# A change to a kernel

A Trainium2 kernel in raw Bass. Each change is traced through the code before it is run; then its result is given, and at the end why.

## The inputs

From the reference program:

~~~python
kernel_name = 'mk_recurrent_d1_jaxref_r8_1e2448'
~~~

The reference program's inputs, by name, type and shape:

~~~text
L0_attn_hidden_states: float32 [2, 512, 512]
L0_attn_in_proj_w: float32 [18560, 512]
L0_attn_conv_w: float32 [10240, 1, 4]
L0_attn_conv_b: float32 [10240]
L0_attn_dt_bias: float32 [128]
L0_attn_D: float32 [128]
L0_attn_norm_w: float32 [8192]
L0_attn_out_proj_w: float32 [512, 8192]
L0_ffn_w1: int32 [5504, 64]
L0_ffn_s1: float32 [11008]
L0_ffn_w2: int32 [5504, 64]
L0_ffn_s2: float32 [11008]
L0_ffn_w3: int32 [5504, 64]
L0_ffn_s3: float32 [11008]
~~~

## The kernel

This version passes the check below. Parts that the changes do not touch are left out, as marked.

~~~python
from contextlib import ExitStack
import concourse.bass as bass
from concourse import mybir
ALU = mybir.AluOpType
ACT = mybir.ActivationFunctionType
F32 = mybir.dt.float32
R32 = mybir.dt.float32r
I32 = mybir.dt.int32
P = 128
SEQS, SEQ, DIM = 2, 512, 512
KT = DIM // P
HEADS, HD = 128, 64
GROUPS, CHUNK = 8, 128
INTER = HEADS * HD
GCH = INTER // GROUPS
HALF = GCH // 2
GH = HEADS // GROUPS
NC = SEQ // CHUNK
TT = SEQS * SEQ // P
CONVS = GCH // P + 2
TILES = GCH // P
BODIES = SEQS * GROUPS
NQ = 4
Q_DT, Q_DEC, Q_CS, Q_CD = range(NQ)
EPS = 1e-5
# ... lines 26 to 29 left out
X_POS = [0, 2, 4, 5, 6, 7, 8, 9]
BC_POS = [1, 3]
class Body:
    def __init__(self, n, seq, group):
        self.n, self.seq, self.group = n, seq, group
    def plus(self, d):
        m = self.seq + d
        if m == self.seq:
            return self
        return Body(self.n + d, m % SEQS, self.group + m // SEQS if m // SEQS else self.group)
    def exists(self):
        return not isinstance(self.n, int) or 0 <= self.n < BODIES
    def is_number(self, n):
        return isinstance(self.n, int) and self.n == n
def at(body, k, d):
    k += d
    return body.plus(k // TILES), k % TILES
def wait(eng, sem, count):
    if isinstance(count, int) and count <= 0:
        return
# ... lines 50 to 68 stand in the diff
def gate_piece(body, k):
    if body.seq == 1 and k >= 2:
        group, pos = body.group + 1, k - 2
    elif body.seq == 0 and k < 2:
        group, pos = body.group, k + 6
# ... lines 74 to 78 left out
def bc_piece(body, k):
    nx = body.plus(1)
    return [(nx, k // 2 - 1)] if k in (2, 4) and nx.exists() else []
def split_mm(pe, dst, terms):
    for i, (a_hi, a_lo, b_hi, b_lo) in enumerate(terms):
        pe.matmul(dst, a_hi, b_hi, start=(i == 0), stop=False)
        pe.matmul(dst, a_hi, b_lo, start=False, stop=False)
# ... lines 86 to 100 stand in the diff
        def sem(name):
            return ctx.enter_context(nc.semaphore(name))
        def alloc(stack, name, shape, dt=F32):
            return stack.enter_context(nc.sbuf_tensor(name, [P] + shape, dt))
        ident = alloc(ctx, "ident", [P])
        mask = alloc(ctx, "mask", [P])
        xn_hi = alloc(ctx, "xn_hi", [KT, SEQS * SEQ], R32)
        xn_lo = alloc(ctx, "xn_lo", [KT, SEQS * SEQ], R32)
        main = ExitStack()
# ... lines 110 to 118 left out
        cw = alloc(main, "cw", [2, CONVS, 5])
        gate_hi = [alloc(main, f"gate_hi{h}", [KT, HALF], R32) for h in range(2)]
        gate_lo = [alloc(main, f"gate_lo{h}", [KT, HALF], R32) for h in range(2)]
        c_t = alloc(main, "c_t", [2, SEQ])
        nw_all = alloc(main, "nw_all", [GROUPS, TILES])
        dc_all = alloc(main, "dc_all", [GROUPS, TILES])
        nw = alloc(main, "nw", [2, TILES])
        dc = alloc(main, "dc", [2, TILES])
        xt = alloc(main, "xt", [4, SEQ])
# ... lines 128 to 134 stand in the diff
        neg_half = alloc(main, "neg_half", [8])
        one = alloc(main, "one", [1])
        pre = ExitStack()
        x_in = alloc(pre, "x_in", [TT, DIM])
        stage = alloc(pre, "stage", [NQ, GROUPS, TILES, 2 * NC])
        wdt_raw = alloc(pre, "wdt_raw", [KT, P])
        wdt_hi = alloc(pre, "wdt_hi", [KT, P], R32)
        qt = [alloc(pre, f"qt{q}", [TT, CHUNK]) for q in range(NQ)]
        soft = alloc(pre, "soft", [TT, CHUNK])
        ecs = alloc(pre, "ecs", [TT, CHUNK])
# ... lines 145 to 151 left out
        ones = alloc(pre, "ones", [CHUNK])
        pre.close()
        wout_hi, wout_lo = [], []
        for h in range(2):
            wout_hi.append(alloc(main, f"wout_hi{h}", [4, DIM], R32))
            wout_lo.append(alloc(main, f"wout_lo{h}", [4, DIM], R32))
            if h == 0:
# ... lines 159 to 169 stand in the diff
        main.close()
        q_raw = [alloc(ctx, f"q_raw{i}", [DIM], I32) for i in range(3)]
# ... lines 172 to 174 left out
        up_hi = [[alloc(ctx, f"up_hi{i}{k}", [KT, P], R32) for k in range(2)] for i in range(2)]
        up_lo = [[alloc(ctx, f"up_lo{i}{k}", [KT, P], R32) for k in range(2)] for i in range(2)]
# ... lines 177 to 182 left out
        bank = [ctx.enter_context(nc.psum_tensor(f"bank{i}", [P, 512], F32)) for i in range(8)]
        ps_a, ps_g, ps_x, ps_y = bank[0:4]
        ps_o = bank[4:8]
# ... lines 186 to 205 left out
        cs_out = sem("cs_out")
        e_out = sem("e_out")
        hp_out = sem("hp_out")
        init_p = sem("init_p")
        rawx_in = [sem(f"rawx_in{i}") for i in range(2)]
        rawb_in = sem("rawb_in")
# ... lines 212 to 218 stand in the diff
        par_done = sem("par_done")
        xp_done, bp_done = sem("xp_done"), sem("bp_done")
        tap0_x, tap0_b = sem("tap0_x"), sem("tap0_b")
        taps_x, taps_b = sem("taps_x"), sem("taps_b")
        xs_done, bs_done = sem("xs_done"), sem("bs_done")
        gate_done = sem("gate_done")
        gev_done = sem("gev_done")
# ... lines 226 to 228 left out
        ss_mm, rs_done, rv_done = sem("ss_mm"), sem("rs_done"), sem("rv_done")
        tx_done = sem("tx_done")
        xdt_done, xw_done = sem("xdt_done"), sem("xw_done")
        min_done, exp_done, sc_done = sem("min_done"), sem("exp_done"), sem("sc_done")
        yd_done, yo_done = sem("yd_done"), sem("yo_done")
        st_mm, st0_done, st1_done, st_done = sem("st_mm"), sem("st0_done"), sem("st1_done"), sem("st_done")
        y1_done, t0_done, add_done, yg_done = sem("y1_done"), sem("t0_done"), sem("add_done"), sem("yg_done")
        hi_done, lo_done, sq_done, sqa_done = sem("hi_done"), sem("lo_done"), sem("sq_done"), sem("sqa_done")
        o_done = sem("o_done")
        zero_done = sem("zero_done")
        acc_done = sem("acc_done")
# ... lines 240 to 252 left out
        g_done = sem("g_done")
        r1_done = sem("r1_done")
# ... lines 255 to 260 stand in the diff
        def store_out(sp, t):
            sp.wait_ge(r2_done, t + 1)
            sp.dma_start(out_t[t], fh[:, t % 2, :]).then_inc(o_out[t % 2], 16)
        @block.sync
        def _(sp):
            for t in range(TT):
# ... lines 267 to 277 left out
            def step(body, k):
                for bd, i in bc_piece(body, k + 1):
                    wait(sp, wlo_b, 2 * bd.n + i)
                    sp.dma_start(raw_b[:, :], w_conv[bd.group, BC_POS[i]]).then_inc(rawb_in, 16)
                bx, kx = at(body, k, 5)
                if bx.exists():
                    if kx > 0:
                        wait(sp, wlo_x, TILES * bx.n + kx - 1)
                    sp.dma_start(raw_x[:, kx % 2, :], w_conv[bx.group, X_POS[kx]]).then_inc(rawx_in[kx % 2], 16)
                nx = body.plus(1)
                if k == 3 and nx.exists() and body.exists():
# ... lines 289 to 307 stand in the diff
                    wait(sp, wlo_o, TILES * group + pos)
                    sp.dma_start(raw_o[:, :], w_out[group, pos]).then_inc(rawo_in, 16)
# ... lines 310 to 325 stand in the diff
                    wait(sp, flo_done[i], m)
                    v = [t[:, :].rearrange("p (k j) -> p k j", k=KT)[:, :, 0:m_rows] for t in (q_raw[i], q_s[i])]
                    sp.dma_start(v[0], wq[:, :, bass.ds(m * P, m_rows)]).then_inc(q_in[i], 16)
                    sp.dma_start(v[1], ws[:, :, bass.ds(m * P, m_rows)]).then_inc(q_in[i], 16)
            def load_down(m, m_rows):
                wait(sp, flo_done[2], m)
# ... lines 332 to 338 stand in the diff
                    sp.dma_start(shl[:, :], shifts[0]).then_inc(sh_in, 16)
                    sp.dma_start(shr[:, :], shifts[1]).then_inc(sh_in, 16)
            over_bodies(sp, step, ahead)
            load_up(1, P)
            sp.wait_ge(acc_done, NC * BODIES)
            sp.dma_start(mamba_d[NC:TT].rearrange("t p d -> p t d"), acc[:, NC:TT, :]).then_inc(mamba_out, 16)
# ... lines 345 to 363 left out
        def _(pe):
# ... lines 365 to 374 left out
            def step(body, k):
# ... lines 376 to 383 left out
                bd, kx = at(body, k, 3)
                if bd.exists():
# ... lines 386 to 389 left out
                    split_mm(pe, ps_a[:, :], [
                        (conv_hi[kx % 2][:, q, :], conv_lo[kx % 2][:, q, :], xn_hi[:, q, t], xn_lo[:, q, t])
                        for q in range(KT)]).then_inc(xp_done, 1)
                if body.exists():
                    wait(pe, t0_done, n)
                    pe.wait_ge(xdt_done, n + 1)
                    pe.wait_ge(sc_done, n + 1)
# ... lines 397 to 403 stand in the diff
                    if k == 0:
                        pe.wait_ge(bt_done, body.n + 1)
                    fp32_chunks(ps_x, lambda c: b_tok[:, c, :], lambda c: xw[:, c * P:(c + 1) * P], range(NC - 1)
                                ).then_inc(st_mm, 1)
                bd, kg = at(body, k, 2)
                if bd.exists():
                    m = TILES * bd.n + kg
                    pe.wait_ge(wlo_g, 8 * bd.group + 4 * (kg // 4) + 4)
# ... lines 412 to 418 stand in the diff
                    if k == 6 and nx.is_number(0):
                        pe.wait_ge(taps_b, 6)
                    if k == 7 and nx.exists():
                        pe.wait_ge(gm_done, nx.n + 1)
                    t = slice(bd.seq * SEQ, (bd.seq + 1) * SEQ)
                    o = slice(kg % 4 * P, kg % 4 * P + P)
# ... lines 425 to 450 stand in the diff
                    if k == 4 and nx.is_number(0):
                        pe.wait_ge(taps_b, 3)
                    project_bc(nx, k - 3)
                if k == 6 and nx.exists():
                    wait(pe, gev_done, TILES * body.n + k + 3)
                    pe.wait_ge(bs_done, 2 * nx.n + 2)
                    fp32_chunks(ps_g, lambda c: b_t[:, c * P:(c + 1) * P],
                                lambda c: c_t[:, nx.seq, c * P:(c + 1) * P], range(NC)).then_inc(gm_mm, 1)
                if k == 7 and nx.exists():
                    wait(pe, gev_done, TILES * body.n + k + 3)
                    for c in range(NC):
                        mm = pe.transpose(ps_g[:, c * P:(c + 1) * P], b_t[:, c * P:(c + 1) * P], ident[:, :])
                    mm.then_inc(bt_mm, 1)
                bd, k1 = at(body, k, 1)
# ... lines 465 to 492 left out
            for b in range(SEQS):
# ... lines 494 to 496 left out
                for q in range(NQ):
                    wait(pe, qt_ev, NQ * (b - 1) + q + 1)
                    for c in range(NC):
                        mm = pe.transpose(qt_bank[q][:, c * P:(c + 1) * P], qt[q][:, NC * b + c, :], ident[:, :])
                    mm.then_inc(qt_tr, 1)
            step(FILL, 7)
            def up(m, k, rows, b, i):
                t = slice(b * SEQ, (b + 1) * SEQ)
                pe.wait_ge(flo_done[i], m + 1)
                wait(pe, fm_done, 2 * m - 2 + b)
                mm = split_mm(pe, bank[4 * k + 2 * b + i][0:rows, :], [
                    (up_hi[i][k][:, kk, 0:rows], up_lo[i][k][:, kk, 0:rows], xn_hi[:, kk, t], xn_lo[:, kk, t])
                    for kk in range(KT)])
# ... lines 510 to 522 stand in the diff
            pe.wait_ge(acc_done, NC * BODIES)
            def tile(m, k, rows):
                for b in range(SEQS):
                    for i in range(2):
                        up(m, k, rows, b, i)
# ... lines 528 to 544 left out
        def _(act):
            def weights(body, k):
                bd, kx = at(body, k, 4)
# ... lines 548 to 558 left out
                for group, pos in gate_piece(body, k):
                    act.wait_ge(rawg_in, 16 * (8 * group + pos + 1))
                    wait(act, gate_done, 2 * TILES * (group - 1) + TILES + (4 if pos < 4 else 8))
                    act.activation(gate_hi[pos // 4][:, pos % 4, :], raw_g[:, :], ACT.Copy).then_inc(whi_g, 1)
                for group, pos in out_piece(body, k):
                    act.wait_ge(rawo_in, 16 * (TILES * group + pos + 1))
# ... lines 565 to 586 stand in the diff
                    if k1 == 0:
# ... lines 588 to 594 stand in the diff
                m = TILES * bd.n + kg
                act.wait_ge(gev_done, m + 1)
                act.activation(gate[:, kg % 4, :], gate[:, kg % 4, :], ACT.Silu).then_inc(gs_done, 1)
            def silu_x(bd, kx):
                m = TILES * bd.n + kx
                act.wait_ge(taps_x, 3 * m + 3)
                wait(act, y1_done, m - 3)
                act.activation(xt[:, kx % 4, :], z[:, kx % 2, :], ACT.Silu).then_inc(xs_done, 1)
# ... lines 603 to 608 stand in the diff
                    pos = X_POS[kx]
                    act.wait_ge(xp_done, m + 1)
                    wait(act, xs_done, m - 1)
                    act.activation(z[:, kx % 2, :], ps_a[:, :], ACT.Identity, scale=cw[:, bd.seq, pos, 3:4],
                                   bias=cw[:, bd.seq, pos, 4:5]).then_inc(tap0_x, 1)
# ... lines 614 to 621 stand in the diff
                        wait(act, sqa_done, (TILES - 1) * pv.n)
                    else:
                        wait(act, sqa_done, (TILES - 1) * pv.n + kp - 1)
                    act.activation((sq_sum if kp == 0 else sq)[:, :], yt[:, kp % 2, :], ACT.Square,
                                   scale=GCH ** -0.5).then_inc(sq_done, 1)
                if k % 2 == 0:
# ... lines 628 to 631 left out
                    bd, kx = at(body, k, 2)
# ... lines 633 to 652 left out
            def step(body, k):
                work_a(body, k)
                weights(body, k)
                work_b(body, k)
# ... lines 657 to 664 left out
            half = [slice(NC * b, NC * (b + 1)) for b in range(SEQS)]
            for b in range(SEQS):
                act.wait_ge(dtp_done, b + 1)
                act.activation(qt[Q_DEC][:, half[b], :].rearrange("p c l -> p (c l)"), bank[4 + b][:, :],
                               ACT.Abs, bias=heads[:, 0:1]).then_inc(pa, 1)
            for b in range(SEQS):
                act.wait_ge(pa, b + 1)
                act.activation(soft[:, half[b], :], qt[Q_DEC][:, half[b], :], ACT.Exp, scale=-1.0).then_inc(pa, 1)
            for b in range(SEQS):
                act.wait_ge(pa, SEQS + b + 1)
# ... lines 675 to 687 stand in the diff
                    step(FILL, 6)
# ... lines 689 to 695 stand in the diff
                act.dma_start(hp_d[b], stage[:, :, :, :, :]).then_inc(hp_out, 16)
            step(FILL, 7)
            def unpack(m, k, rows, parts):
                for i in parts:
                    act.wait_ge(val_done[i], m + 1)
                    if i < 2:
                        wait(act, up_done, 2 * m - 2)
                        act.activation(up_hi[i][k][:, :, 0:rows],
                                       q_s[i][:, :].rearrange("p (k j) -> p k j", k=KT)[:, :, 0:rows],
                                       ACT.Copy).then_inc(fhi_done[i], 1)
# ... lines 706 to 717 stand in the diff
            unpack(0, 0, P, DOWN)
# ... lines 719 to 735 left out
        def _(dve):
            def taps(bd, pos, zi, src, ready, done, i):
                dve.wait_ge(ready, i + 1)
                for d in range(1, 4):
                    if d > 1:
                        dve.wait_ge(done, 3 * i + d - 1)
                    dve.scalar_tensor_tensor(z[:, zi, d:SEQ], src[:, 0:SEQ - d], cw[:, bd.seq, pos, 3 - d:4 - d],
                                             z[:, zi, d:SEQ], ALU.mult, ALU.add).then_inc(done, 1)
            def step(body, k):
                n = TILES * body.n + k
# ... lines 746 to 755 stand in the diff
                        dve.wait_ge(dc_done, 2)
                    wait(dve, tap0_x, TILES * (nx.n - 1))
                    wait(dve, taps_b, 6 * (nx.n - 1))
                    wait(dve, taps_x, 3 * TILES * (nx.n - 1))
                    wait(dve, lo_done, TILES * (nx.n - 1))
                    dve.tensor_copy(cw[:, nx.seq, :, :], cw_all[:, nx.group, :, :]).then_inc(par_done, 1)
                    dve.tensor_copy(nw[:, nx.seq, :], nw_all[:, nx.group, :]).then_inc(par_done, 1)
                    dve.tensor_copy(dc[:, nx.seq, :], dc_all[:, nx.group, :]).then_inc(par_done, 1)
                if body.exists():
                    dve.wait_ge(tx_done, n + 1)
                    if k == 0:
# ... lines 767 to 796 stand in the diff
                    wait(dve, acc_done, NC * before.n)
                    for c in range(NC):
# ... lines 799 to 816 stand in the diff
                    wait(dve, sq_done, n - 1)
# ... lines 818 to 828 stand in the diff
                    dve.tensor_copy(state[:, 0, :], ps_x[:, 0:P]).then_inc(st0_done, 1)
                    for c in range(1, NC - 1):
                        dve.wait_ge((st0_done, st1_done)[c - 1], n + 1 if c == 1 else 2 * n + 2)
# ... lines 832 to 849 stand in the diff
                    dve.bn_stats(bn[:, t, :], x_in[:, t, :]).then_inc(bn_done, 1)
# ... lines 851 to 916 left out
            def unpack(m, k, rows, parts):
                for i in parts:
                    dve.wait_ge(q_in[i], 32 * (m + 1))
                    if i < 2:
                        cols = [t[:, :].rearrange("p (k j) -> p k j", k=KT)[:, :, 0:rows] for t in (q_raw[i], q_s[i])]
                        dve.tensor_scalar(cols[0][0:64], cols[0][0:64], 4, None,
                                          ALU.arith_shift_right).then_inc(nib_done[i], 1)
                        dve.tensor_scalar(cols[0][64:128], cols[0][64:128], 28, 28, ALU.logical_shift_left,
                                          ALU.arith_shift_right).then_inc(nib_done[i], 1)
                    else:
                        cols = [q_raw[i][0:rows, :], q_s[i][0:rows, :]]
                        if isinstance(m, int) and m == 0:
                            dve.wait_ge(sh_in, 32)
                        dve.tensor_tensor(cols[0], cols[0], shl[0:rows, :], ALU.logical_shift_left).then_inc(nib_done[i], 1)
                        dve.wait_ge(nib_done[i], 2 * m + 1)
                        dve.tensor_tensor(cols[0], cols[0], shr[0:rows, :], ALU.arith_shift_right).then_inc(nib_done[i], 1)
                for i in parts:
                    cols = ([t[:, :].rearrange("p (k j) -> p k j", k=KT)[:, :, 0:rows] for t in (q_raw[i], q_s[i])]
                            if i < 2 else [q_raw[i][0:rows, :], q_s[i][0:rows, :]])
# ... lines 936 to 943 stand in the diff
            def hidden(m, k, rows):
                for b in range(SEQS):
                    dve.wait_ge(fs_done, 2 * m + b + 1)
                    wait(dve, hlo_done, 2 * m + b - 1)
                    dve.tensor_tensor(fh[0:rows, b, :], bank[4 * k + 2 * b + 1][0:rows, :], fa[0:rows, b, :],
                                      ALU.mult).then_inc(fm_done, 1)
# ... lines 950 to 955 left out
        def _(pool):
            pool.memset(neg_half[:, :], -0.5).then_inc(init_p, 1)
            pool.memset(one[:, :], 1.0).then_inc(init_p, 1)
            for b in range(SEQS):
                t = slice(NC * b, NC * b + NC)
                pool.wait_ge(bn_done, 2 * NC * (b + 1))
                pool.tensor_scalar(ln_r[:, t], mv[:, t, 1], EPS, None, ALU.add).then_inc(lnr_done, 1)
# ... lines 963 to 966 left out
            def step(body, k):
# ... lines 968 to 982 stand in the diff
                                       ).then_inc(yg_done, 1)
                bd, kx = at(body, k, 4)
                if bd.exists():
                    pool.wait_ge(whi_x, TILES * bd.n + kx + 1)
                    pool.tensor_tensor(conv_lo[kx % 2][:, :, :],
                                       raw_x[:, kx % 2, :].rearrange("p (k j) -> p k j", k=KT),
# ... lines 989 to 1011 left out
            def unpack(m, k, rows, parts):
                for i in parts:
                    pool.wait_ge(fhi_done[i], m + 1)
                    if i < 2:
                        v = q_s[i][:, :].rearrange("p (k j) -> p k j", k=KT)[:, :, 0:rows]
                        pool.tensor_tensor(up_lo[i][k][:, :, 0:rows], v, up_hi[i][k][:, :, 0:rows].bitcast(F32),
                                           ALU.subtract).then_inc(flo_done[i], 1)
                    else:
# ... lines 1020 to 1027 stand in the diff
            pool.wait_ge(mamba_out, 16 * SEQS)
            def hidden(m, k, rows):
                for b in range(SEQS):
                    t = slice(b * SEQ, (b + 1) * SEQ)
# ... lines 1032 to 1038 left out
def over_tiles(eng, tile, first=1):
# ... lines 1040 to 1045 left out
UP, DOWN = (0, 1), (2,)
# ... lines 1047 to 1085 left out
    def up(w, s):
        q = w.reshape(HIDDEN, KT, 64).transpose(2, 1, 0)
        sc = s.reshape(HIDDEN, KT, 2).transpose(2, 1, 0)
        return (np.broadcast_to(q[None], (2, 64, KT, HIDDEN)).reshape(P, KT, HIDDEN),
                np.broadcast_to(sc[:, None], (2, 64, KT, HIDDEN)).reshape(P, KT, HIDDEN))
# ... lines 1091 to 1108 left out
~~~

## The check

Each version is built for the chip and then run in the instruction-level simulator with its race detector on. The run must end, and the outputs must be finite and agree with the reference within bounds. A version can fail by a data race, a semaphore race, a deadlock, NaN or inf, wrong values, a read of memory that it has not written, or a refusal by the build. The simulator fills memory that was never written with NaN and refuses most reads of bytes that still belong to an earlier tile. The race detector takes semaphore waits and drains, with what follows from them, as order. Queue order serves between TensorE's matmuls and transposes, except in the row-tile case below; on another engine it does not order a compute instruction's write after an earlier compute instruction's read, whatever the distance. It also counts as data races, when nothing orders them, two engines on one PSUM bank and 32-partition quadrant, reads included; two matmuls from different row tiles of one tiling mode into one bank and quadrant; and two Pool instructions in which different Q7 cores both read or both write the same 16 partitions, the cores being counted from each operand's start partition. A wait on an engine's compute instruction covers its earlier compute instructions. Most reads of SBUF or PSUM bytes last written under another tensor's name are refused, padding included.

## Change 1, to the kernel above

~~~diff
--- before.py
+++ after.py
@@ -50,19 +50,12 @@
     eng.wait_ge(sem, count)
 FILL, DRAIN = Body(-1, 1, -1), Body(BODIES, 0, GROUPS)
 def over_bodies(eng, step, ahead):
-    for seq in range(SEQS):
+    for n in range(BODIES):
         for k in range(TILES):
-            step(Body(seq, seq, 0), k)
-    with eng.Fori(1, GROUPS - 1) as g:
-        for seq in range(SEQS):
-            for k in range(TILES):
-                step(Body(g * SEQS + seq, seq, g), k)
-    for seq in range(SEQS):
-        for k in range(TILES):
-            step(Body(SEQS * (GROUPS - 1) + seq, seq, GROUPS - 1), k)
-            if seq == SEQS - 1:
+            step(Body(n, n % SEQS, n // SEQS), k)
+            if n == BODIES - 1:
                 ahead(k)
-    for k in range(2):
+    for k in range(3):
         step(DRAIN, k)
 def group_exists(group):
     return not isinstance(group, int) or 0 <= group < GROUPS
@@ -86,15 +79,16 @@
         mm = pe.matmul(dst, a_lo, b_hi, start=False, stop=(i == len(terms) - 1))
     return mm
 def by_head(ap):
-    return ap.rearrange("p (u d) -> p u d", d=HD)
-def per_head(hp, q, k, chunks, cols):
-    return hp[:, q, k, 0:2 * chunks].unsqueeze(2).broadcast_to((P, 2 * chunks, cols))
+    return ap.rearrange("p (c j d) -> p c j d", j=2, d=HD)
+def per_token(hp, q, k, chunks):
+    return (hp[:, q, k, :].rearrange("p (j c) -> p c j", j=2)[:, 0:chunks, :].unsqueeze(3)
+            .broadcast_to((P, chunks, 2, HD)))
 def build(nc, x, w_conv, w_gate, w_out, w_dt, conv_p, norm_p, head_p, consts, w1q, w1s, w3q, w3s,
           w2q, w2s, shifts, out):
     x_t = x.rearrange("b (t p) d -> (b t) p d", p=P)
     out_t = out.rearrange("b (t p) d -> (b t) p d", p=P)
-    cs_d = nc.dram_tensor("cs_d", (TT, HEADS, CHUNK), F32).ap()
-    e_d = nc.dram_tensor("e_d", (TT, HEADS, CHUNK), F32).ap()
+    cs_d = nc.dram_tensor("cs_d", (SEQS, HEADS, SEQ), F32).ap()
+    e_d = nc.dram_tensor("e_d", (SEQS, HEADS, SEQ), F32).ap()
     hp_d = nc.dram_tensor("hp_d", (SEQS, P, NQ, GROUPS, TILES, 2 * NC), F32).ap()
     mamba_d = nc.dram_tensor("mamba_d", (TT, P, DIM), F32).ap()
     with ExitStack() as ctx:
@@ -128,7 +122,7 @@
         gm = alloc(main, "gm", [NC, CHUNK])
         b_tok = alloc(main, "b_tok", [NC, P])
         gate = alloc(main, "gate", [4, SEQ])
-        lm = [alloc(main, f"lm{i}", [2 * NC, CHUNK]) for i in range(2)]
+        lm = [alloc(main, f"lm{i}", [2 * NC, CHUNK]) for i in range(3)]
         hp = [alloc(main, f"hp{h}", [NQ, TILES, 2 * NC]) for h in range(2)]
         rstd = alloc(main, "rstd", [NC])
         rstd_sum = alloc(main, "rstd_sum", [NC])
@@ -159,11 +153,10 @@
                 acc = alloc(main, "acc", [TT, DIM])
         sq = alloc(main, "sq", [SEQ])
         sq_sum = alloc(main, "sq_sum", [SEQ])
-        y_hi = alloc(main, "y_hi", [SEQ], R32)
-        y_lo = alloc(main, "y_lo", [SEQ], R32)
+        y_hi = alloc(main, "y_hi", [2, SEQ], R32)
+        y_lo = alloc(main, "y_lo", [2, SEQ], R32)
         yt = alloc(main, "yt", [2, SEQ])
-        t0 = alloc(main, "t0", [NC - 1, CHUNK])
-        ec = [alloc(main, f"ec{i}", [NC - 1, CHUNK]) for i in range(2)]
+        ec = [alloc(main, f"ec{i}", [(NC - 1) * CHUNK]) for i in range(2)]
         xdt = alloc(main, "xdt", [NC * P])
         xw = alloc(main, "xw", [(NC - 1) * P])
         state = alloc(main, "state", [NC - 1, P])
@@ -212,7 +205,7 @@
         rawg_in = sem("rawg_in")
         rawo_in = sem("rawo_in")
         hp_in = [sem(f"hp_in{i}") for i in range(2)]
-        row_in = [sem(f"row_in{i}") for i in range(2)]
+        row_in = [sem(f"row_in{i}") for i in range(3)]
         ec_in = [sem(f"ec_in{i}") for i in range(2)]
         whi_x, whi_b, whi_g, whi_o = sem("whi_x"), sem("whi_b"), sem("whi_g"), sem("whi_o")
         wlo_x, wlo_b, wlo_g, wlo_o = sem("wlo_x"), sem("wlo_b"), sem("wlo_g"), sem("wlo_o")
@@ -255,6 +248,8 @@
         r2_done = sem("r2_done")
         s_in = [sem(f"s_in{i}") for i in range(2)]
         o_out = [sem(f"o_out{i}") for i in range(2)]
+        def sums(body):
+            return ps_x if body.is_number(BODIES - 1) else ps_g
         block = ctx.enter_context(nc.Block())
         N_CHAIN_ACT = 3 * SEQS + 1 + TT
         N_CHAIN_DVE = 3 * SEQS + 2 + TT
@@ -289,19 +284,19 @@
                     if body.is_number(0):
                         sp.wait_ge(hp_out, 16 * SEQS)
                     load_hp(nx)
-                bd, kr = at(body, k, 2)
-                if bd.exists():
-                    wait(sp, yd_done, TILES * bd.n + kr - 1)
-                    sp.dma_start(lm[kr % 2][:, :, :].rearrange("p (c j) l -> p c j l", j=2),
-                                 cs_d[NC * bd.seq:NC * bd.seq + NC, bass.ds(bd.group * GH + 2 * kr, 2), :]
-                                 .partition_broadcast(P)).then_inc(row_in[kr % 2], 16)
+                bd, kr = at(body, k, 3)
+                if bd.exists():
+                    m = TILES * bd.n + kr
+                    wait(sp, yd_done, m - 2)
+                    sp.dma_start(lm[m % 3][:, :, :].rearrange("p (j c) l -> p j (c l)", j=2),
+                                 cs_d[bd.seq, GH * bd.group + 2 * kr:GH * bd.group + 2 * kr + 2, :]
+                                 .partition_broadcast(P)).then_inc(row_in[m % 3], 16)
                 bd, ke = at(body, k, 1)
                 if bd.exists():
-                    wait(sp, t0_done, TILES * bd.n + ke - 1)
+                    wait(sp, add_done, TILES * bd.n + ke - 1)
                     for j in range(2):
-                        sp.dma_start(ec[ke % 2][HD * j:HD * j + HD, :, :],
-                                     e_d[NC * bd.seq + 1:NC * bd.seq + NC, bass.ds(bd.group * GH + 2 * ke + j, 1), :]
-                                     .rearrange("c o l -> c (o l)").partition_broadcast(HD)
+                        sp.dma_start(ec[ke % 2][HD * j:HD * j + HD, :],
+                                     e_d[bd.seq, GH * bd.group + 2 * ke + j, CHUNK:SEQ].partition_broadcast(HD)
                                      ).then_inc(ec_in[ke % 2], 16)
                 bd, k1 = at(body, k, 1)
                 for group, pos in out_piece(bd, k1):
@@ -310,16 +305,17 @@
                 for group, pos in gate_piece(bd, k1):
                     wait(sp, wlo_g, 8 * group + pos)
                     sp.dma_start(raw_g[:, :], w_gate[group, pos]).then_inc(rawg_in, 16)
-                if k == 3 and body.is_number(BODIES - 1):
+                if k == 4 and body.is_number(BODIES - 1):
                     sp.wait_ge(acc_done, NC * (BODIES - 1))
                     sp.dma_start(mamba_d[0:NC].rearrange("t p d -> p t d"), acc[:, 0:NC, :]).then_inc(mamba_out, 16)
-            for k in range(1, 6):
+            for k in range(1, 5):
                 step(FILL, k)
-            sp.wait_ge(cs_out, 16)
+            sp.wait_ge(cs_out, 16 * SEQS)
+            step(FILL, 5)
             sp.wait_ge(hp_out, 16)
             load_hp(Body(0, 0, 0))
             step(FILL, 6)
-            sp.wait_ge(e_out, 16)
+            sp.wait_ge(e_out, 16 * SEQS)
             step(FILL, 7)
             def load_up(m, m_rows):
                 for i, (wq, ws) in enumerate(((w1q, w1s), (w3q, w3s))):
@@ -332,7 +328,7 @@
                 sp.dma_start(q_raw[2][0:m_rows, :], w2q[bass.ds(m * P, m_rows), :]).then_inc(q_in[2], 16)
                 sp.dma_start(q_s[2][0:m_rows, :], w2s[bass.ds(m * P, m_rows), :]).then_inc(q_in[2], 16)
             def ahead(s):
-                if s == 5:
+                if s == 4:
                     sp.wait_ge(xp_done, TILES * BODIES)
                     load_up(0, P)
                     load_down(0, P)
@@ -397,7 +393,7 @@
                     for c in range(NC):
                         for j in range(2):
                             mm = pe.matmul(ps_y[HD * j:HD * j + HD, c * P:(c + 1) * P],
-                                           xdt[:, c * P + HD * j:c * P + HD * j + HD], lm[k % 2][:, 2 * c + j, :],
+                                           xdt[:, c * P + HD * j:c * P + HD * j + HD], lm[n % 3][:, NC * j + c, :],
                                            start=True, stop=True)
                     mm.then_inc(yd_done, 1)
                     pe.wait_ge(xw_done, n + 1)
@@ -412,7 +408,7 @@
                     wait(pe, gev_done, m)
                     if k == 0:
                         pe.wait_ge(bt_done, body.n + 1)
-                    if k == 1 and body.exists():
+                    if k == 2 and body.exists():
                         wait(pe, rs_done, body.n)
                     if k in (4, 5) and nx.exists():
                         pe.wait_ge(taps_b, 3 * (2 * nx.n + k - 4) + 3)
@@ -425,26 +421,32 @@
                     split_mm(pe, ps_g[:, :], [
                         (gate_hi[kg // 4][:, q, o], gate_lo[kg // 4][:, q, o], xn_hi[:, q, t], xn_lo[:, q, t])
                         for q in range(KT)]).then_inc(gate_done, 1)
-                if pv.exists():
-                    pe.wait_ge(lo_done, n)
-                    pe.wait_ge(wlo_o, TILES * pv.group + kp + 1)
+                po, ko = at(body, k, -2)
+                if po.exists():
+                    pe.wait_ge(lo_done, n - 1)
+                    pe.wait_ge(wlo_o, TILES * po.group + ko + 1)
                     for c in range(NC):
-                        if kp == 0:
-                            wait(pe, acc_done, NC * (pv.n - 1) + c + 1)
+                        if ko == 0:
+                            wait(pe, acc_done, NC * (po.n - 1) + c + 1)
                         o = slice(c * P, (c + 1) * P)
-                        w = (wout_hi[kp // 4][:, kp % 4, :], wout_lo[kp // 4][:, kp % 4, :])
-                        first, last = kp == 0, kp == TILES - 1
-                        pe.matmul(ps_o[c][:, :], y_hi[:, o], w[0], start=first, stop=False)
-                        pe.matmul(ps_o[c][:, :], y_hi[:, o], w[1], start=False, stop=False)
-                        mm = pe.matmul(ps_o[c][:, :], y_lo[:, o], w[0], start=False, stop=last)
+                        w = (wout_hi[ko // 4][:, ko % 4, :], wout_lo[ko // 4][:, ko % 4, :])
+                        first, last = ko == 0, ko == TILES - 1
+                        pe.matmul(ps_o[c][:, :], y_hi[:, ko % 2, o], w[0], start=first, stop=False)
+                        pe.matmul(ps_o[c][:, :], y_hi[:, ko % 2, o], w[1], start=False, stop=False)
+                        mm = pe.matmul(ps_o[c][:, :], y_lo[:, ko % 2, o], w[0], start=False, stop=last)
                     mm.then_inc(o_done, 1)
-                if k == 0 and pv.exists():
-                    wait(pe, gev_done, TILES * body.n + 3 if body.exists() else TILES * BODIES)
-                    pe.wait_ge(sqa_done, (TILES - 1) * (pv.n + 1))
-                    if pv.is_number(0):
+                before = body.plus(-1)
+                if k == 1 and before.exists():
+                    ss = sums(before)
+                    if body.exists():
+                        wait(pe, gev_done, TILES * body.n + k + 3)
+                    else:
+                        wait(pe, st_done, TILES * BODIES)
+                    pe.wait_ge(sqa_done, (TILES - 1) * (before.n + 1))
+                    if before.is_number(0):
                         pe.wait_ge(init_p, 2)
                     for c in range(NC):
-                        mm = pe.matmul(ps_g[:, c:c + 1], sq_sum[:, c * P:(c + 1) * P], one[:, :], start=True, stop=True)
+                        mm = pe.matmul(ss[:, c:c + 1], sq_sum[:, c * P:(c + 1) * P], one[:, :], start=True, stop=True)
                     mm.then_inc(ss_mm, 1)
                 if k in (3, 4) and nx.exists():
                     wait(pe, gev_done, TILES * body.n + k + 3)
@@ -510,13 +512,14 @@
                 if i == 1:
                     mm.then_inc(up_done, 1)
             def ahead(s):
-                if s == 7:
+                if s == 6:
                     pe.wait_ge(taps_x, 3 * TILES * BODIES)
                     up(0, 0, P, 0, 0)
+                if s == 7:
+                    pe.wait_ge(gev_done, TILES * BODIES)
+                    up(0, 0, P, 0, 1)
             over_bodies(pe, step, ahead)
             pe.wait_ge(rs_done, BODIES)
-            up(0, 0, P, 0, 1)
-            pe.wait_ge(st_done, TILES * BODIES)
             up(0, 0, P, 1, 0)
             pe.wait_ge(t0_done, TILES * BODIES)
             up(0, 0, P, 1, 1)
@@ -565,22 +568,12 @@
                     if body.is_number(0) and pos == 0:
                         act.wait_ge(xnt_done, TT)
                     if body.is_number(0) and pos == 4:
-                        act.wait_ge(cs_out, 16)
-                        act.wait_ge(e_out, 16)
+                        act.wait_ge(cs_out, 16 * SEQS)
+                        act.wait_ge(e_out, 16 * SEQS)
                         act.wait_ge(qt_tr, NQ * SEQS)
                     wait(act, o_done, 2 * TILES * (group - 1) + TILES + pos + 1)
                     act.activation(wout_hi[pos // 4][:, pos % 4, :], raw_o[:, :], ACT.Copy).then_inc(whi_o, 1)
             def work_a(body, k):
-                nx = body.plus(1)
-                if k in (4, 5) and nx.exists():
-                    i = k - 4
-                    act.wait_ge(bp_done, 2 * nx.n + i + 1)
-                    wait(act, bs_done, 2 * nx.n + i)
-                    if i == 0:
-                        act.wait_ge(par_done, 3 * (nx.n + 1))
-                    pos = BC_POS[i]
-                    act.activation(z[:, 2, :], ps_g[:, :], ACT.Identity, scale=cw[:, nx.seq, pos, 3:4],
-                                   bias=cw[:, nx.seq, pos, 4:5]).then_inc(tap0_b, 1)
                 bd, k1 = at(body, k, 1)
                 if bd.exists():
                     m = TILES * bd.n + k1
@@ -588,7 +581,7 @@
                         act.wait_ge(hp_in[bd.seq], 16 * (bd.group + 1))
                     act.wait_ge(min_done, m + 1)
                     for u in range(2 * NC):
-                        e = act.activation(lm[k1 % 2][:, u, :], lm[k1 % 2][:, u, :], ACT.Exp,
+                        e = act.activation(lm[m % 3][:, u, :], lm[m % 3][:, u, :], ACT.Exp,
                                            bias=hp[bd.seq][:, Q_CS, k1, u:u + 1])
                     e.then_inc(exp_done, 1)
             def silu_gate(bd, kg):
@@ -603,6 +596,15 @@
             def work_b(body, k):
                 n = TILES * body.n + k
                 nx = body.plus(1)
+                if k in (4, 5) and nx.exists():
+                    i = k - 4
+                    act.wait_ge(bp_done, 2 * nx.n + i + 1)
+                    wait(act, bs_done, 2 * nx.n + i)
+                    if i == 0:
+                        act.wait_ge(par_done, 3 * (nx.n + 1))
+                    pos = BC_POS[i]
+                    act.activation(z[:, 2, :], ps_g[:, :], ACT.Identity, scale=cw[:, nx.seq, pos, 3:4],
+                                   bias=cw[:, nx.seq, pos, 4:5]).then_inc(tap0_b, 1)
                 bd, kx = at(body, k, 3)
                 if bd.exists():
                     m = TILES * bd.n + kx
@@ -614,8 +616,8 @@
                 pv, kp = at(body, k, -1)
                 if pv.exists():
                     act.wait_ge(yg_done, n)
-                    wait(act, o_done, n - 1)
-                    act.activation(y_hi[:, :], yt[:, kp % 2, :], ACT.Copy, scale=nw[:, pv.seq, kp:kp + 1]
+                    wait(act, o_done, n - 2)
+                    act.activation(y_hi[:, kp % 2, :], yt[:, kp % 2, :], ACT.Copy, scale=nw[:, pv.seq, kp:kp + 1]
                                    ).then_inc(hi_done, 1)
                     if kp == 0:
                         wait(act, ss_mm, pv.n)
@@ -675,13 +677,15 @@
                 act.activation(ecs[:, half[b], :], soft[:, half[b], :], ACT.Ln, bias=1.0).then_inc(pa, 1)
             step(FILL, 4)
             act.wait_ge(pd, N_CHAIN_DVE)
-            act.dma_start(cs_d.rearrange("t h l -> h t l"), qt[Q_CS][:, :, :]).then_inc(cs_out, 16)
+            for b in range(SEQS):
+                act.dma_start(cs_d[b].rearrange("h (c l) -> h c l", c=NC), qt[Q_CS][:, half[b], :]).then_inc(cs_out, 16)
             act.activation(ecs[:, :, :], qt[Q_CS][:, :, :], ACT.Exp).then_inc(pa, 1)
             for c in range(TT):
                 act.activation(qt[Q_DEC][:, c, :], qt[Q_CS][:, c, :], ACT.Exp, bias=qt[Q_CS][:, c, CHUNK - 1:CHUNK],
                                scale=-1.0).then_inc(pa, 1)
             act.wait_ge(pa, 3 * SEQS + 1)
-            act.dma_start(e_d.rearrange("t h l -> h t l"), ecs[:, :, :]).then_inc(e_out, 16)
+            for b in range(SEQS):
+                act.dma_start(e_d[b].rearrange("h (c l) -> h c l", c=NC), ecs[:, half[b], :]).then_inc(e_out, 16)
             step(FILL, 5)
             for b in range(SEQS):
                 if b:
@@ -689,7 +693,7 @@
                     act.wait_ge(hp_out, 16 * b)
                 for q in range(NQ):
                     act.wait_ge(qt_tr, NQ * b + q + 1)
-                    act.activation(stage[:, q, :, :, :].rearrange("p g k (c j) -> p c (g k) j", c=NC),
+                    act.activation(stage[:, q, :, :, :].rearrange("p g k (j c) -> p c (g k) j", c=NC),
                                    qt_bank[q][:, :].rearrange("p (c u j) -> p c u j", c=NC, j=2),
                                    ACT.Copy, scale=-1.0 if q == Q_CS else 1.0).then_inc(qt_ev, 1)
                 act.wait_ge(qt_ev, NQ * (b + 1))
@@ -706,12 +710,12 @@
                     else:
                         act.activation(w2_hi[0:rows, m, :], q_s[i][0:rows, :], ACT.Copy).then_inc(fhi_done[i], 1)
             def ahead(s):
-                if s == 6:
+                if s == 5:
                     act.wait_ge(bs_done, 2 * BODIES)
                     act.wait_ge(wlo_g, 8 * GROUPS)
                     act.wait_ge(wlo_o, TILES * GROUPS)
-                if s in (6, 7):
-                    unpack(0, 0, P, UP[s - 6:s - 5])
+                if s in (5, 6):
+                    unpack(0, 0, P, UP[s - 5:s - 4])
             over_bodies(act, step, ahead)
             unpack(1, 1, P, UP)
             act.wait_ge(acc_done, NC * BODIES)
@@ -746,10 +750,10 @@
                 nx = body.plus(1)
                 pv, kp = at(body, k, -1)
                 before = body.plus(-1)
-                if k == 1 and before.exists():
+                if k == 2 and before.exists():
                     dve.wait_ge(ss_mm, before.n + 1)
                     wait(dve, rv_done, before.n)
-                    dve.tensor_scalar(rstd_sum[:, :], ps_g[:, 0:NC], EPS, None, ALU.add).then_inc(rs_done, 1)
+                    dve.tensor_scalar(rstd_sum[:, :], sums(before)[:, 0:NC], EPS, None, ALU.add).then_inc(rs_done, 1)
                 if k == 2 and nx.exists():
                     if nx.is_number(0):
                         dve.wait_ge(small_in, 16 * 5)
@@ -767,30 +771,27 @@
                         dve.wait_ge(hp_in[body.seq], 16 * (body.group + 1))
                     wait(dve, yd_done, n)
                     dve.tensor_tensor(by_head(xdt[:, :]), by_head(ps_x[:, :]),
-                                      per_head(hp[body.seq], Q_DT, k, NC, HD), ALU.mult).then_inc(xdt_done, 1)
+                                      per_token(hp[body.seq], Q_DT, k, NC), ALU.mult).then_inc(xdt_done, 1)
                     wait(dve, st_mm, n)
                     dve.tensor_tensor(by_head(xw[:, :]), by_head(ps_x[:, 0:(NC - 1) * P]),
-                                      per_head(hp[body.seq], Q_DEC, k, NC - 1, HD), ALU.mult).then_inc(xw_done, 1)
+                                      per_token(hp[body.seq], Q_DEC, k, NC - 1), ALU.mult).then_inc(xw_done, 1)
                 if pv.exists():
                     dve.wait_ge(yo_done, n)
                     dve.wait_ge(ec_in[kp % 2], 32 * (TILES // 2 * pv.n + kp // 2 + 1))
-                    wait(dve, add_done, n - 1)
-                    dve.tensor_tensor(t0[:, :, :], ps_y[:, P:NC * P].rearrange("p (c l) -> p c l", c=NC - 1),
-                                      ec[kp % 2][:, :, :], ALU.mult).then_inc(t0_done, 1)
+                    dve.tensor_tensor(ec[kp % 2][:, :], ps_y[:, P:NC * P], ec[kp % 2][:, :], ALU.mult
+                                      ).then_inc(t0_done, 1)
                 if k == 0 and body.exists():
                     dve.wait_ge(bt_mm, body.n + 1)
                     wait(dve, st_mm, n)
                     dve.tensor_copy(b_tok[:, :, :], ps_g[:, :].rearrange("p (c n) -> p c n", c=NC)
                                     ).then_inc(bt_done, 1)
-                if k in (4, 5) and nx.exists():
-                    taps(nx, BC_POS[k - 4], 2, ps_g, tap0_b, taps_b, 2 * nx.n + k - 4)
                 if k == 7 and nx.exists():
                     dve.wait_ge(gm_mm, nx.n + 1)
                     wait(dve, sc_done, n + 1)
                     dve.tensor_tensor(gm[:, :, :], ps_g[:, :].rearrange("p (c l) -> p c l", c=NC),
                                       mask[:, :].unsqueeze(1).broadcast_to((P, NC, CHUNK)), ALU.mult
                                       ).then_inc(gm_done, 1)
-                if k == 1 and before.exists():
+                if k == 2 and before.exists():
                     dve.wait_ge(rv_done, before.n + 1)
                     dve.wait_ge(o_done, TILES * (before.n + 1))
                     dve.wait_ge(zero_done, 1)
@@ -799,18 +800,24 @@
                         t = NC * before.seq + c
                         dve.scalar_tensor_tensor(acc[:, t, :], ps_o[c][:, :], rstd[:, c:c + 1], acc[:, t, :],
                                                  ALU.mult, ALU.add).then_inc(acc_done, 1)
+                bd, kr = at(body, k, 2)
+                if bd.exists():
+                    m = TILES * bd.n + kr
+                    if kr == 0:
+                        dve.wait_ge(hp_in[bd.seq], 16 * (bd.group + 1))
+                    dve.wait_ge(row_in[m % 3], 16 * (m // 3 + 1))
+                    dve.scalar_tensor_tensor(lm[m % 3][:, :, :],
+                                             hp[bd.seq][:, Q_CS, kr, :].unsqueeze(2).broadcast_to((P, 2 * NC, CHUNK)),
+                                             -1.0, lm[m % 3][:, :, :], ALU.mult, ALU.min).then_inc(min_done, 1)
                 bd, k1 = at(body, k, 1)
                 if bd.exists():
                     m = TILES * bd.n + k1
                     dve.wait_ge(exp_done, m + 1)
                     if k1 == 0:
                         dve.wait_ge(gm_done, bd.n + 1)
-                    heads_lm = lm[k1 % 2][:, :, :].rearrange("p (c j) l -> p c j l", j=2)
-                    dve.tensor_tensor(heads_lm, heads_lm, gm[:, :, :].unsqueeze(2).broadcast_to((P, NC, 2, CHUNK)),
-                                      ALU.mult).then_inc(sc_done, 1)
-                bd, kx = at(body, k, 3)
-                if bd.exists():
-                    taps(bd, X_POS[kx], kx % 2, ps_a, tap0_x, taps_x, TILES * bd.n + kx)
+                    lm_c = lm[m % 3][:, :, :].rearrange("p (j c) l -> p j (c l)", j=2)
+                    dve.tensor_tensor(lm_c, lm_c, gm[:, :, :].rearrange("p c l -> p (c l)").unsqueeze(1)
+                                      .broadcast_to((P, 2, SEQ)), ALU.mult).then_inc(sc_done, 1)
                 if body.exists():
                     dve.wait_ge(yd_done, n + 1)
                     wait(dve, lo_done, n - 1)
@@ -818,11 +825,6 @@
                     dve.wait_ge(par_done, 3 * (body.n + 1))
                     dve.scalar_tensor_tensor(yt[:, k % 2, :], xt[:, k % 4, :], dc[:, body.seq, k:k + 1], ps_y[:, :],
                                              ALU.mult, ALU.add).then_inc(y1_done, 1)
-                if pv.exists():
-                    dve.wait_ge(hi_done, n)
-                    wait(dve, o_done, n - 1)
-                    dve.scalar_tensor_tensor(y_lo[:, :], yt[:, kp % 2, :], nw[:, pv.seq, kp:kp + 1],
-                                             y_hi[:, :].bitcast(F32), ALU.mult, ALU.subtract).then_inc(lo_done, 1)
                 if body.exists():
                     dve.wait_ge(st_mm, n + 1)
                     wait(dve, yo_done, n)
@@ -832,18 +834,21 @@
                         for j in range(2):
                             o = slice(HD * j, HD * j + HD)
                             ins = dve.scalar_tensor_tensor(
-                                state[:, c, o], state[:, c - 1, o], hp[body.seq][:, Q_CD, k, 2 * c + j:2 * c + j + 1],
+                                state[:, c, o], state[:, c - 1, o], hp[body.seq][:, Q_CD, k, NC * j + c:NC * j + c + 1],
                                 ps_x[:, c * P + HD * j:c * P + HD * j + HD], ALU.mult, ALU.add)
                             if c == 1:
                                 ins.then_inc(st1_done, 1)
                     ins.then_inc(st_done, 1)
-                bd, kr = at(body, k, 2)
-                if bd.exists():
-                    if kr == 0:
-                        dve.wait_ge(hp_in[bd.seq], 16 * (bd.group + 1))
-                    dve.wait_ge(row_in[kr % 2], 16 * (TILES // 2 * bd.n + kr // 2 + 1))
-                    dve.scalar_tensor_tensor(lm[kr % 2][:, :, :], per_head(hp[bd.seq], Q_CS, kr, NC, CHUNK), -1.0,
-                                             lm[kr % 2][:, :, :], ALU.mult, ALU.min).then_inc(min_done, 1)
+                if k in (4, 5) and nx.exists():
+                    taps(nx, BC_POS[k - 4], 2, ps_g, tap0_b, taps_b, 2 * nx.n + k - 4)
+                bd, kx = at(body, k, 3)
+                if bd.exists():
+                    taps(bd, X_POS[kx], kx % 2, ps_a, tap0_x, taps_x, TILES * bd.n + kx)
+                if pv.exists():
+                    dve.wait_ge(hi_done, n)
+                    wait(dve, o_done, n - 2)
+                    dve.scalar_tensor_tensor(y_lo[:, kp % 2, :], yt[:, kp % 2, :], nw[:, pv.seq, kp:kp + 1],
+                                             y_hi[:, kp % 2, :].bitcast(F32), ALU.mult, ALU.subtract).then_inc(lo_done, 1)
             for b in range(SEQS):
                 for t in range(NC * b, NC * b + NC):
                     dve.wait_ge(x_in_s[t], 16)
@@ -936,8 +941,8 @@
                     dve.wait_ge(nib_done[i], 2 * m + 2)
                     dve.tensor_tensor(cols[1], cols[0], cols[1], ALU.mult).then_inc(val_done[i], 1)
             def ahead(s):
-                if s in (6, 7):
-                    unpack(0, 0, P, UP[s - 6:s - 5])
+                if s in (5, 6):
+                    unpack(0, 0, P, UP[s - 5:s - 4])
             over_bodies(dve, step, ahead)
             unpack(1, 1, P, UP)
             unpack(0, 0, P, DOWN)
@@ -968,15 +973,15 @@
                 n = TILES * body.n + k
                 pv, kp = at(body, k, -1)
                 before = body.plus(-1)
-                if k == 1 and before.exists():
+                if k == 2 and before.exists():
                     pool.wait_ge(rs_done, before.n + 1)
                     wait(pool, acc_done, NC * before.n)
                     pool.tensor_tensor(rstd[:, :], rstd_sum[:, :], neg_half[:, 0:NC], ALU.pow).then_inc(rv_done, 1)
                 if pv.exists():
                     pool.wait_ge(t0_done, n)
                     pool.wait_ge(y1_done, n)
-                    o = yt[:, kp % 2, P:NC * P].rearrange("p (c l) -> p c l", c=NC - 1)
-                    pool.tensor_tensor(o, o, t0[:, :, :], ALU.add).then_inc(add_done, 1)
+                    pool.tensor_tensor(yt[:, kp % 2, P:SEQ], yt[:, kp % 2, P:SEQ], ec[kp % 2][:, :], ALU.add
+                                       ).then_inc(add_done, 1)
                     pool.wait_ge(gs_done, n)
                     pool.wait_ge(add_done, n)
                     pool.tensor_tensor(yt[:, kp % 2, :], yt[:, kp % 2, :], gate[:, kp % 4, :], ALU.mult
@@ -1020,8 +1025,8 @@
                         pool.tensor_tensor(w2_lo[0:rows, m, :], q_s[i][0:rows, :], w2_hi[0:rows, m, :].bitcast(F32),
                                            ALU.subtract).then_inc(flo_done[i], 1)
             def ahead(s):
-                if s in (6, 7):
-                    unpack(0, 0, P, UP[s - 6:s - 5])
+                if s in (5, 6):
+                    unpack(0, 0, P, UP[s - 5:s - 4])
             over_bodies(pool, step, ahead)
             unpack(1, 1, P, UP)
             unpack(0, 0, P, DOWN)
~~~

### Trace

1. Hunks in order.
- `over_bodies` is unrolled to 16 bodies, with DRAIN steps 0..2. `per_head` becomes `per_token`, and head columns change to (j c) order.
- `cs_d` and `e_d` become [2, 128, 512], with two stores each, so `cs_out`/`e_out` reach 32.
- `lm` grows to 3 slots and `row_in` to 3 semaphores. `y_hi`/`y_lo` become double. `t0` is gone, and the product lands in `ec`.
- `sums(body)` picks `ps_g`, or `ps_x` for body 15.
- SP: rows load 3 steps ahead. `ec` loads wait on `add_done`. The `ahead` loads run at s=4.
- PE: output matmuls move to offset -2. The sum of squares moves from k=0 to k=1. The `rs_done` wait moves to k=2. Ahead ups run at s=6 and s=7.
- ACT: `tap0_b` moves from `work_a` to `work_b`, `y_hi` waits `o_done` n-2, and ahead runs at 5, 6.
- DVE: `rs` and `acc` move to k=2. min moves before the mask product. Taps and `y_lo` move to the end.
- Pool: `rv` moves to k=2, and the add reads `ec`.

2. Row layout. `cs_d[b]` is written as "h (c l)" and read as 2 heads by 512 into `lm` "p j (c l)", so column block u = 4j+c. `stage` is packed (j c), so the ACT bias `hp[..., u]` matches. PE reads `lm[n % 3][:, NC * j + c, :]`, Q_CD uses `NC * j + c`, and `per_token` unfolds (j c) into c, j. All agree.

3. `lm` slots. Is slot m%3 still in use when refilled? SP waits `yd_done` m-2, so tile m-3 has been consumed. The load count is `m // 3 + 1`: tile 0 gives 16, tile 3 gives 32, tile 127 (slot 1) gives 16*43. This is right, one transfer in flight per slot.

4. `ec`. DVE writes the product in place on 128 partitions over 384 columns, after 32 increments from two loads. The pool reads it after `t0_done` n. The reload of tile m waits `add_done` m-1, so tile m-2 has been added. In SP's (body, k) step ke = k+1, so tile n+1 waits for the add of tile n-1, which the pool makes in step n. DVE needs the load of tile n-1 there, issued in SP step n-2. No cycle here.

5. `y_hi`/`y_lo`. Tile n-1 goes to slot (n-1)%2 after `o_done` n-2, i.e. tile n-3 has been multiplied. PE makes tile n-3 in step n-1. PE step n reads tile n-2 after `lo_done` n-1. The slots and counts fit.

6. `acc`. At k=2 DVE waits `o_done` 8*(before.n+1). PE issues that last tile at k=1. PE at k=2, ko=0, waits `acc_done` for the earlier body. DVE reaches it after `rs_done`, and the pool's `rv_done` needs only `rs_done` and earlier acc. This closes.

7. Sum of squares at k=1. PE in body 1, k=1 (n=9): gate tile m = 8*1+3 = 11 is projected into `ps_g`, `gate_done` 12. Then `wait(pe, gev_done, TILES * body.n + k + 3)` asks for 8+1+3 = 12, the evacuation of that same tile. Only afterwards does it issue the matmul that makes `ss_mm` 1. In the old order, k=0 asked for 8+3 = 11, tile 10, projected in step 0.

8. Who else waits on `ss_mm`? ACT's `work_b` at body 1, k=1 has pv = body 1, kp = 0, so it runs `wait(act, ss_mm, pv.n)`, that is `ss_mm` >= 1, before the Square into `sq_sum`. Before the change, PE gave that in step (1,0), whose only ACT needs were gate evacuation 11 and earlier squares, all in ACT's step (1,0) or before. Now ACT step (1,1) waits for PE step (1,1).

9. Can `gev_done` 12 arrive while ACT stands there? Who increments it? The evacuation reads PSUM and writes `gate`. The Trainium skill says GpSimd cannot access PSUM, so the pool is out, and so is DMA. TensorE writes only PSUM. DVE's whole `step` is printed between the context and the hunks (old lines 744 to 846), and no line in it writes `gate`. ACT remains.

10. Where in ACT's step? `step` runs `work_a`, `weights`, `work_b`. `work_a` is printed whole, with only Exp after the move. `work_b` is printed whole from its `def` to `if k % 2 == 0:` (`tap0_b`, `tap0_x`, `y_hi`, the `ss_mm` wait, Square). None evacuates the gate. Two gaps remain: 11 lines of `weights`, which must hold the x and b/c weight roundings (`whi_x`, `whi_b`), and the lines after the Square, which must hold the silus. The exact line is left out. The gap of `weights` is nearly filled by its two roundings, so the evacuation belongs to the tail of `work_b`, behind the `ss_mm` wait.

11. Does any earlier ACT step supply tile 11? No: its projection is in PE step (1,1), after `wait(pe, gev_done, 11)`. ACT's step (1,0) evacuates tile 10. So ACT stands at `ss_mm` >= 1 with evacuation 12 behind it, and PE stands at `gev_done` >= 12 with the `ss_mm` matmul behind it. ScalarE's queue is strict FIFO by the Trainium skill, so the later evacuation cannot pass. Body 0 has no such cycle: `wait` with 0 returns at once, and `before` does not exist.

12. Moved `tap0_b` and taps. In step 4 PE's gate projection waits `taps_b`, which needs ACT `tap0_b` and the DVE tail. The DVE tail needs `yd_done` and `st_mm`, both issued earlier in PE's step, and ACT's `tap0_b` stands before `y_hi`. No cycle from that move.

13. The end. DRAIN k=1 writes `ps_x` after `st_done` 128. DVE reads it at k=2, and `up(0,0,P,1,0)` follows `rs_done` 16. `up(0,0,P,0,1)` in bank 1 follows `gev_done` 128. SP's ahead at s=4 waits `xp_done` 128, which PE gives in its own step 4 (kx=7). These orders hold. Aliasing with the hidden allocations cannot be settled.

14. Weighing. Data layout, slot counts and tail banks trace clean. The sum-of-squares move turns a wait on the previous step into a mutual wait between PE and ACT at body 1, k=1, on every schedule, provided the gate evacuation sits behind the Square, the place the printed lines leave for it. The forecast is a hang.

Verdict before the run: it deadlocks (chance of passing: 12 in 100).

### Result

The version deadlocked.

~~~text
DeadlockException: Deadlock detected!
simulate(): machine quiescent with 7 timeline(s) still parked — deadlock:
  Core 0: ACT waits for PE, PE waits for ACT.
  The program has branches, so an instruction said to be still to come may never run.
  Core 0: ACT is stuck at I-12124 (EventSemaphore, just before kernel.py:627): ss_mm (Sem166) is 0 and must be >= 1. PE I-2343 (Matmult, kernel.py:449) would add 1, but comes 4 instructions after I-2339, where PE is stuck; 15 more instructions would add to it.
  Core 0: PE is stuck at I-2339 (EventSemaphore, just before kernel.py:449): gev_done (Sem160) is 11 and must be >= 12. ACT I-12128 (Activation, kernel.py:654) would add 1, but comes 3 instructions after I-12124, where ACT is stuck; 116 more instructions would add to it.
  Core 0: DVE is stuck at I-16719 (TensorScalarPtr, kernel.py:756): ss_mm (Sem166) is 0 and must be >= 1. PE I-2343 (Matmult, kernel.py:449) would add 1, but comes 4 instructions after I-2339, where PE is stuck; 15 more instructions would add to it.
  Core 0: PL is stuck at I-21729 (TensorTensor, kernel.py:979): rs_done (Sem167) is 0 and must be >= 1. DVE I-16719 (TensorScalarPtr, kernel.py:756) would add 1, but DVE is stuck at it; 15 more instructions would add to it.
  Core 0: SP is stuck at I-197 (DMACopy, kernel.py:291): yd_done (Sem175) is 10 and must be >= 11. PE I-2379 (Matmult, kernel.py:395) would add 1, but comes 35 instructions after I-2339, where PE is stuck; 117 more instructions would add to it.
~~~

## Trying a fix

Step 11 found it: PE, at `gev_done` 11 of 12, holds back `ss_mm` 1; ACT, waiting for that, holds back the evacuation three instructions later. Line 654 directly precedes `def step`, ending `work_b`. The repair must put Square and its waits behind the evacuation, leaving PE's move alone.

~~~diff
--- before.py
+++ after.py
@@ -620,11 +620,4 @@
                     act.activation(y_hi[:, kp % 2, :], yt[:, kp % 2, :], ACT.Copy, scale=nw[:, pv.seq, kp:kp + 1]
                                    ).then_inc(hi_done, 1)
-                    if kp == 0:
-                        wait(act, ss_mm, pv.n)
-                        wait(act, sqa_done, (TILES - 1) * pv.n)
-                    else:
-                        wait(act, sqa_done, (TILES - 1) * pv.n + kp - 1)
-                    act.activation((sq_sum if kp == 0 else sq)[:, :], yt[:, kp % 2, :], ACT.Square,
-                                   scale=GCH ** -0.5).then_inc(sq_done, 1)
                 if k % 2 == 0:
                     for d in range(2):
@@ -653,8 +646,19 @@
                     wait(act, yg_done, m - 3)
                     act.activation(gate[:, kg % 4, :], ps_g[:, :], ACT.Copy).then_inc(gev_done, 1)
+            def square(body, k):
+                pv, kp = at(body, k, -1)
+                if pv.exists():
+                    if kp == 0:
+                        wait(act, ss_mm, pv.n)
+                        wait(act, sqa_done, (TILES - 1) * pv.n)
+                    else:
+                        wait(act, sqa_done, (TILES - 1) * pv.n + kp - 1)
+                    act.activation((sq_sum if kp == 0 else sq)[:, :], yt[:, kp % 2, :], ACT.Square,
+                                   scale=GCH ** -0.5).then_inc(sq_done, 1)
             def step(body, k):
                 work_a(body, k)
                 weights(body, k)
                 work_b(body, k)
+                square(body, k)
             for t in range(TT):
                 act.wait_ge(xnt_done, t + 1)
~~~

ACT evacuates tile 11 before it waits on `ss_mm`, so PE can pass `gev_done` 12. Counts and the one Square per step stay. DVE guards `yt` with `sq_done` n-1, an earlier step's Square, so its later place should close no cycle. The risk lies in left-out accumulation code, aliasing and later bodies that the deadlock hid; passing looks more likely than not. Chance of passing: 77 in 100.

The patched version passed the check.

The run confirms the cure in the simulator: with Square behind the evacuation, neither engine holds back the other's increment. The patched version was not run on a chip. PE's move to `k == 1` stays whole. The patch gives up running Square ahead of the evacuation and of the rest of `work_b`, in each step, although it waits for `ss_mm` only at `kp == 0`. So the "must" of the try is too strict: moving only the Square at `kp == 0`, with its waits, would break this cycle too (not run).

## Why change 1 failed

The rule comes from the code: two in-order engines hang when the increment that each one awaits stands behind the other's wait and nothing else supplies it. Before the change the block stood at `k == 0` and asked for 11, which ACT gives in step (1,0), where kp = 7 and `ss_mm` is not awaited. A chip would hang too (not run). The Trainium skill's page on debugging hangs names unsatisfiable semaphore waits as a usual cause.

The trace in hindsight. Steps 7, 8 and 11 decided it, and their conclusions hold. The "only" in step 8 is too strong: PE's old step (1,0) also waits `lo_done` 8, which needs the `y_hi` that ACT writes in its step (1,0), ahead of the Square. Step 10 rested on left-out lines: it placed the gate evacuation behind the Square by elimination and by how full the gap in `weights` looked. The message confirms that place. The patched version keeps the `lm`, `ec`, `y_hi`, `acc` and taps changes of steps 3 to 6 and 12, and the tail of step 13 with the last sums at DRAIN k = 1, so those closings hold in the simulator. The aliasing that step 13 left open raised no report there.

To carry over. When a block that posts a semaphore moves to a later pipeline step, recompute the waits inside it for the new step. Then check whether the engine that must satisfy them waits, anywhere ahead of that increment in its own order, for a count that the block posts.
